# A change to a kernel

A Trainium2 kernel in raw Bass. Each change is traced through the code before it is run; then its result is given, and at the end why.

## The inputs

From the reference program:

~~~python
kernel_name = 'mk_gnn_ffn_d1_gnn_r32_d83b63'
~~~

The reference program's inputs, by name, type and shape:

~~~text
x: float32 [3125, 256]
src: int32 [53125]
dst: int32 [53125]
L0_gnn_W1: float32 [256, 256]
L0_gnn_b1: float32 [256]
L0_gnn_W2: float32 [256, 256]
L0_gnn_b2: float32 [256]
L0_gnn_W_ih: float32 [768, 256]
L0_gnn_b_ih: float32 [768]
L0_gnn_W_hh: float32 [768, 256]
L0_gnn_b_hh: float32 [768]
L0_ffn_Wg: float32 [256, 8]
L0_ffn_bg: float32 [8]
L0_ffn_bias: float32 [8]
L0_ffn_W1: float32 [8, 256, 512]
L0_ffn_b1: float32 [8, 512]
L0_ffn_W2: float32 [8, 512, 256]
L0_ffn_b2: float32 [8, 256]
~~~

## The kernel

This version passes the check below. Parts that the changes do not touch are left out, as marked.

~~~python
from contextlib import ExitStack
import concourse.bass as bass
from concourse import mybir
F32 = mybir.dt.float32
F32R = mybir.dt.float32r
F16 = mybir.dt.float16
F8 = mybir.dt.float8e4
I32 = mybir.dt.int32
U16 = mybir.dt.uint16
U32 = mybir.dt.uint32
ALU = mybir.AluOpType
ACT = mybir.ActivationFunctionType
AX = mybir.AxisListType
P = 128
N = 3125
D = 256
E = 53125
STEPS = 6
DT = D // P
NT = (N + P - 1) // P
NPAD = NT * P
TAIL = N - (NT - 1) * P
G3 = 3 * D
GT = G3 // P
# ... lines 25 to 27 left out
WIN_COL = [t * P for t in WIN_T0]
WIN_LEN = [n * P for n in WIN_TILES]
WIN_LEN[-1] = N + N % 2 - WIN_COL[-1]
SW = 16
NSL = (N + SW - 1) // SW
GROUP = 28
RING = 4
NSL = (NSL + GROUP - 1) // GROUP * GROUP
TURNS = NSL // GROUP
ACOLS = NSL * SW
# ... lines 38 to 40 left out
NB = (E + BE - 1) // BE
CG = (NB + P - 1) // P
CB = (CG + 1) // 2 * P
SLOTS = 3
# ... lines 45 to 49 left out
EARLY = max(u for u in range(USES) if USE_WIN[u] < NW - 1) + 1
FILL_A = sum(USE_WIN[u] < 3 for u in range(USES))
# ... lines 52 to 57 stand in the diff
TILE = 512
TT = TILE // P
MAX_TILES = (2 * N + NX * (TILE - 1)) // TILE
# ... lines 61 to 67 left out
def gnn_ffn(nc, x, src, dst, W1, b1, W2, b2, W_ih, b_ih, W_hh, b_hh, Wg, bg, bias, F1, fb1, F2, fb2, out):
    stack = ExitStack()
    with stack:
        sems = {}
        def sem(name):
            if name not in sems:
                sems[name] = stack.enter_context(nc.semaphore(name))
            return sems[name]
        def allocator(scope):
            return lambda name, shape, dt: scope.enter_context(nc.sbuf_tensor(name, shape, dt))
        sb = allocator(stack)
        bank = [stack.enter_context(nc.psum_tensor(f"bank{i}", [P, 512], F32)) for i in range(8)]
        ident = sb("ident", [P, P], F32)
# ... lines 81 to 95 left out
        cand = ab("cand", [P, NT, NX], F32)
        hot1 = ab("hot1", [P, NT, NX], F32)
# ... lines 98 to 122 stand in the diff
        degree = gb("degree", [P, ACOLS], U16)
        prep = ExitStack()
        pp = allocator(prep)
        xa = pp("xa", [P, NT, D], F32)
        w1n = pp("w1n", [P, DT, D], F32)
        w2n = pp("w2n", [P, DT, D], F32)
        win = pp("win", [P, GT, D], F32)
        whn = pp("whn", [P, GT, D], F32)
        wit = pp("wit", [P, DT, G3], F32)
        e_src = pp("e_src", [P, CG, P], I32)
# ... lines 133 to 144 stand in the diff
        row_t = bb("row_t", [P, CB], F32)
        exact_sum = bb("exact_sum", [P, NT * SW], F32)
        slot_id = bb("slot_id", [P, SLOTS], F32)
# ... lines 148 to 170 left out
        small = bb("small", [P, 16], F32)
        smalli = bb("smalli", [P, 16], I32)
        b1_col = bb("b1_col", [P, DT], F32)
# ... lines 174 to 202 stand in the diff
        slot_of = fb("slot_of", [P, 2, NT], U32)
        tiles_of = fb("tiles_of", [P, NX + 1], I32)
        wg = fb("wg", [P, DT, NX], F32)
# ... lines 206 to 212 stand in the diff
        expo2 = fb("expo2", [P, NT], F32)
        all_ones = fb("all_ones", [P, P], F16)
        before = fb("before", [P, P], F16)
# ... lines 216 to 219 left out
        x1 = fb("x1", [P, NT, D], F32)
        final = ExitStack()
        y_pair = allocator(final)("y_pair", [P, NT, 2, D], F32)
# ... lines 223 to 228 stand in the diff
        ffn.close()
        x1_dram = nc.dram_tensor("x1_scratch", (NPAD, D), F32, kind="Internal").ap()
        slot_in = nc.dram_tensor("slot_in", (SLOT_ROWS, D), F32, kind="Internal").ap()
# ... lines 232 to 244 left out
        def _(sp):
# ... lines 246 to 259 left out
            sp.dma_start(w1n[:], W1.rearrange("(t p) i -> p t i", p=P)).then_inc(inputs, 16)
            sp.dma_start(w2n[:], W2.rearrange("(t p) i -> p t i", p=P)).then_inc(inputs, 16)
            sp.dma_start(win[:], W_ih.rearrange("(t p) i -> p t i", p=P)).then_inc(inputs, 16)
            sp.dma_start(whn[:], W_hh.rearrange("(t p) i -> p t i", p=P)).then_inc(inputs, 16)
# ... lines 264 to 267 left out
            sp.dma_start(xa[0:TAIL, NT - 1, :], x[(NT - 1) * P:N, :]).then_inc(sem("x_in"), 16)
# ... lines 269 to 277 left out
            with sp.If(slow > 0):
                with sp.Fori(0, NSL) as sl:
                    c0 = sp.snap(sl * SW)
# ... lines 281 to 285 left out
                def load_planes(w):
                    n, c0 = WIN_LEN[w], WIN_COL[w]
# ... lines 288 to 366 left out
            pool.wait_ge(sem("var_ready"), 1)
# ... lines 368 to 384 left out
            pool.wait_ge(sem("var_ready"), 2)
# ... lines 386 to 418 left out
        def _(dve):
            chain = [0]
            def link(ins):
                chain[0] += 1
                ins.then_inc(sem("dve_prep"), 1)
                dve.wait_ge(sem("dve_prep"), chain[0])
# ... lines 425 to 446 left out
            last.then_inc(sem("edge_table"), 1)
# ... lines 448 to 477 left out
            last.then_inc(sem("picked"), 1)
            dve.wait_ge(sem("x_in"), 32)
            for t in range(NT):
                last = v.bn_stats(st[:, t, :], xa[:, t, :])
            link(last)
# ... lines 483 to 489 stand in the diff
            link(v.tensor_reduce(small[:, 2:4], b1_col[:].rearrange("p (t a) -> p t a", a=1), AX.X, ALU.add, apply_absolute_value=True))
# ... lines 491 to 545 stand in the diff
                v.tensor_tensor(slot_key[:, h * half_n:(h + 1) * half_n, :], bank[2 + h][:, 0:half_n * SLOTS].rearrange("p (n s) -> p n s", s=SLOTS),
                                slice_off[:, h * half_n:(h + 1) * half_n].rearrange("p (n a) -> p n a", a=1).broadcast_to([P, half_n, SLOTS]), ALU.subtract)
# ... lines 548 to 552 left out
            v.tensor_scalar(deg_key[:], deg_keyi[:].rearrange("p (n a) -> p n a", a=1).broadcast_to([P, NSL * SLOTS, 2]), float(KEY), -1.0, ALU.min, ALU.max).then_inc(sem("slot_tables"), 1)
            for u in range(USES):
                m = min(2, NT - 2 * u) * P
# ... lines 556 to 562 stand in the diff
                dve.wait_ge(sem("hots_full"), GROUP * i + GROUP)
                v.tensor_copy(turn_row[:], slot_row[:].rearrange("p a b -> p (a b)")[:, bass.ds(i * TURN_SLOTS, TURN_SLOTS)]
                              .rearrange("p (n a) -> p n a", a=1).broadcast_to([P, TURN_SLOTS, 2]))
                v.tensor_copy(turn_key[:], slot_key[:].rearrange("p a b -> p (a b)")[:, bass.ds(i * TURN_SLOTS, TURN_SLOTS)]).then_inc(sem("turn_key"), 1)
                dve.wait_ge(sem("turn_key"), i + 1)
                for b in range(GROUP):
                    dve.wait_ge(sem("hot_free"), GROUP * i + (b + 1))
                    if b == GROUP // 2:
                        dve.wait_ge(sem("deg_sum"), i + 1)
                        v.tensor_tensor(deg_hot[:].rearrange("p b s (c two) -> p (b s) c two", two=2),
                                        iota_row[:, 0:SW].rearrange("p (a c two) -> p a c two", a=1, two=2).broadcast_to([P, TURN_SLOTS, SW // 2, 2]),
                                        deg_key[:, bass.ds(i * TURN_SLOTS, TURN_SLOTS), :].rearrange("p n (a two) -> p n a two", a=1)
                                        .broadcast_to([P, TURN_SLOTS, SW // 2, 2]), ALU.is_equal).then_inc(sem("deg_hot"), 1)
# ... lines 576 to 593 left out
            with dve.If(slow > 0):
# ... lines 595 to 607 left out
                for w in range(NW):
                    dve.wait_ge(sem("exact_deg_sum"), w + 1)
# ... lines 610 to 615 stand in the diff
            dve.wait_ge(sem("gate_ops"), LEAD)
            def relu_lo(g, u):
                m = min(2, NT - 2 * u)
                dve.wait_ge(sem("relu_hi"), g + 1)
                v.scalar_tensor_tensor(r_lo[:, 2 * u:2 * u + m, :].rearrange("p t d -> p (t d)"), bank[RELU_BANK[u]][:, 0:m * D], 0.0,
                                       r_hi[:, 2 * u:2 * u + m, :].rearrange("p t d -> p (t d)"), ALU.max, ALU.subtract)\
                 .then_inc(sem("relu_lo"), 1)
            def msg_lo(s, w):
# ... lines 624 to 630 stand in the diff
                h = dve.snap(half(s, w, f)) if not isinstance(s, int) else half(s, w, f)
                mine = h * GATE_OPS + LEAD
# ... lines 633 to 636 left out
                a, z, xn = gate_a[:, 0:n], gate_z[:, 0:n], x_new[:, f, 0:n]
                def op(ins):
                    ins.then_inc(sem("gate_ops"), 1)
# ... lines 640 to 645 left out
                dve.wait_ge(sem("gate_acts"), theirs + 1)
                op(v.scalar_tensor_tensor(a, bank[6][:, 0:n], hn_bias[:, f:f + 1], a, ALU.add, ALU.mult))
                dve.wait_ge(sem("gate_sums"), full + 4)
                dve.wait_ge(sem("gate_ops"), mine + 3)
                op(v.tensor_tensor(a, bank[7][:, 0:n], a, ALU.add))
# ... lines 651 to 667 stand in the diff
            with dve.Fori(0, STEPS) as s:
# ... lines 669 to 683 left out
                gates(s, NW - 1, 1)
# ... lines 685 to 691 stand in the diff
                dve.wait_ge(sem("rows"), u + 1)
                xs = x1[:, 2 * u:2 * u + m, :].rearrange("p t d -> p (t d)")
                v.tensor_tensor(xs, xs, bank[u % 2][:, 0:m * D], ALU.add).then_inc(sem("x1_sum"), 1)
# ... lines 695 to 703 left out
            v.tensor_scalar(rstd2[:], mv2[:, :, 1], 1e-5, None, ALU.add).then_inc(sem("var_ready"), 1)
            dve.wait_ge(sem("gate_in"), 64)
            link(v.tensor_copy(wg_r[0][:], wg[:]))
            v.tensor_tensor(wg_r[1][:], wg[:], wg_r[0][:].bitcast(F32), ALU.subtract).then_inc(sem("wg_split"), 1)
# ... lines 708 to 711 left out
            for t in range(NT):
                v.tensor_scalar(x1[:, t, :], x1[:, t, :], mv2[:, t, 0:1], rstd2[:, t:t + 1], ALU.subtract, ALU.mult)\
                 .then_inc(sem("x1_norm"), 1)
# ... lines 715 to 723 stand in the diff
            def over_tiles(row):
                return row[:].rearrange("p (a e) -> p a e", a=1).broadcast_to([P, NT, NX])
# ... lines 726 to 739 left out
            v.tensor_tensor(top[:, 2, :], top[:, 1, :], top[:, 0, :], ALU.subtract).then_inc(sem("top_diff"), 1)
# ... lines 741 to 768 left out
            for c in range(CHUNKS):
                dve.wait_ge(sem("chunk_hi"), c + 1)
                hi, lo = chunk_dst(c)
                src_ = raw[c % 4][:] if c % 4 < DT else raw[c % 4][:].rearrange("p (t d) -> p t d", t=2)
                v.tensor_tensor(lo, src_, hi.bitcast(F32), ALU.subtract).then_inc(sem("chunk_lo"), 1)
            def split_tile(turn):
                dve.wait_ge(sem("xt_hi2"), turn)
                for f in range(DT):
                    v.tensor_tensor(xt_lo[:, f, :], bank[4 + f][:], xt_hi[:, f, :].bitcast(F32), ALU.subtract).then_inc(sem("xt_split"), 1)
# ... lines 778 to 782 left out
            for e in range(NX):
                tiles = dve.value_load(tiles_of[0:1, e:e + 1], min_val=0, max_val=MAX_TILES)
                with dve.If(tiles > 0):
                    with dve.Fori(0, tiles):
                        n = dve.snap(done)
                        for h in range(HT):
# ... lines 789 to 792 left out
                            v.tensor_tensor(h_lo[:, h, :], act_h[h % 2][:], h_hi[:, h, :].bitcast(F32), ALU.subtract).then_inc(sem("h_lo"), 1)
                        split_tile(n + 2)
                        dve.wait_ge(sem("y_stored"), 16 * n + 1)
                        for j in range(2):
                            dve.wait_ge(sem("y_sums"), 2 * n + (j + 3))
                            v.tensor_tensor(slot_y[:, 2 * j:2 * j + 2, :], bank[6 + j][:].rearrange("p (t d) -> p t d", t=2),
                                            out_bias[:, e:e + 1, :].broadcast_to([P, 2, D]), ALU.add).then_inc(sem("y_ready"), 1)
                        dve.reg_add(done, done, 1)
            dve.wait_ge(sem("x1_in"), 16)
            for t in range(NT):
# ... lines 803 to 805 left out
                v.scalar_tensor_tensor(x1[0:m, t, :], y_pair[0:m, t, 0, :], top[0:m, 4, t:t + 1], x1[0:m, t, :], ALU.mult, ALU.add).then_inc(sem("first_summed"), 1)
                dve.wait_ge(sem("first_summed"), t + 1)
                v.scalar_tensor_tensor(x1[0:m, t, :], y_pair[0:m, t, 1, :], top[0:m, 5, t:t + 1], x1[0:m, t, :], ALU.mult, ALU.add).then_inc(sem("summed"), 1)
        @block.scalar
        def _(act):
            a = nc.scalar
            act.wait_ge(sem("w_tr"), 1)
# ... lines 813 to 824 stand in the diff
                a.activation(x_hi[:, :, 2 * P * u:2 * P * u + m], bank[6 + u % 2][:, 0:DT * m].rearrange("p (t n) -> p t n", t=DT),
                             ACT.Copy).then_inc(sem("xt_hi"), 1)
            with act.Fori(0, TURNS) as i:
                for b in range(GROUP):
# ... lines 829 to 832 left out
                    a.activation(stage[b // 2 % 2][:, :, (b % 2) * SW:(b % 2 + 1) * SW], bank[b % RING][:, 0:NT * SW].rearrange("p (q c) -> p q c", c=SW),
                                 ACT.Copy, saturate=False, accum_out=over_turn[:, b:b + 1]).then_inc(sem("stage_full"), 1)
                act.wait_ge(sem("stage_full"), GROUP * i + (GROUP + RING))
                a.activation(over[:, bass.ds(GROUP * i, GROUP)], over_turn[:], ACT.Copy).then_inc(sem("over_kept"), 1)
                act.wait_ge(sem("over_kept"), i + 1)
                act.wait_ge(sem("deg_sum"), i + 2)
                a.activation(degree[:, bass.ds(i * (GROUP * SW), GROUP * SW)], bank[6][:, 0:GROUP * SW], ACT.Copy).then_inc(sem("deg_done"), 1)
            slow = read_slow_flag(act)
            with act.If(slow > 0):
                with act.Fori(0, NSL) as sl:
# ... lines 843 to 845 left out
                    a.activation(exact_part[0][:], bank[0][:, 0:NT * SW], ACT.Copy).then_inc(sem("exact_hi"), 1)
                act.wait_ge(sem("exact_deg_sum"), NW)
                act.wait_ge(sem("exact_stored"), EXACT_STORED)
            act.wait_ge(sem("stage_free"), NSL // 2 + 2)
# ... lines 850 to 854 left out
            def msg_hi(s, w):
                n = WIN_LEN[w]
                if w:
# ... lines 858 to 874 stand in the diff
                a.activation(x_hi[:, :, c0:c0 + n], x_new[:, :, 0:n], ACT.Copy).then_inc(sem("state_hi"), 1)
# ... lines 876 to 895 left out
            def logit_rows(g):
                n = min(4, NT - 4 * g) * P
                act.wait_ge(sem("logits_t"), g + 1)
                a.activation(logit_t[:, g * 4 * P:g * 4 * P + n], bank[6 + g % 2][0:NX, 0:n], ACT.Copy).then_inc(sem("logit_rows"), 1)
# ... lines 900 to 906 stand in the diff
            for g in range(LG - 2, LG):
# ... lines 908 to 910 left out
            for c in range(CHUNKS):
                act.wait_ge(sem(f"chunk_in{c % 4}"), 16 * (c // 4 + 1))
                hi, lo = chunk_dst(c)
                src_ = raw[c % 4][:] if c % 4 < DT else raw[c % 4][:].rearrange("p (t d) -> p t d", t=2)
                a.activation(hi, src_, ACT.Copy).then_inc(sem("chunk_hi"), 1)
# ... lines 916 to 925 left out
            for e in range(NX):
                tiles = act.value_load(tiles_of[0:1, e:e + 1], min_val=0, max_val=MAX_TILES)
                with act.If(tiles > 0):
                    with act.Fori(0, tiles):
                        n = act.snap(done)
                        act.wait_ge(sem("y_sums"), 2 * n + 2)
                        for h in range(HT):
                            i = e * HT + h
                            act.wait_ge(sem("h_sums"), HT * n + (h + 1))
                            a.activation(h_hi[:, h, :], bank[h][:], ACT.Relu, bias=hid_bias[:, i:i + 1]).then_inc(sem("h_hi"), 1)
# ... lines 936 to 938 left out
        def _(pe):
            mm = nc.tensor.matmul
# ... lines 941 to 954 left out
            pe.wait_ge(sem("edge_table"), 1)
# ... lines 956 to 958 left out
            pe.wait_ge(sem("w1_scaled"), 1)
            for t in range(DT):
# ... lines 961 to 968 stand in the diff
                if j >= 2:
                    pe.wait_ge(sem("wit_ready"), j - 1)
# ... lines 971 to 1003 stand in the diff
                    for g in range(CG):
                        last = mm(bank[(2 - 2 * i) + h][:, 0:half_n], e_f[i][:, g, :], picked[:, g, h * half_n:(h + 1) * half_n],
# ... lines 1006 to 1017 left out
            pe.wait_ge(sem("w_lo"), 9)
            pe.wait_ge(sem("slot_tables"), 1)
            pe.wait_ge(sem("state_lo"), NW)
            for name, n in (("stage_full", RING), ("hot_free", 2), ("hots_full", GROUP), ("stage_free", 2), ("deg_sum", 1), ("deg_done", 1)):
                mm(bank[5][:, 0:2], ones_h[:], ones_h[:, 0:2], start=True, stop=True).then_inc(sem(name), n)
            with pe.Fori(0, TURNS) as i:
                for b in range(GROUP):
                    pe.wait_ge(sem("stage_full"), GROUP * i + (b + 1))
                    pe.wait_ge(sem("hots_full"), GROUP * i + (b + GROUP + 1))
                    for s in range(SLOTS):
                        k = (b % 2) * SLOTS + s
                        ins = mm(bank[b % RING][:, 0:NT * SW], hot_row[b // 2 % 2][:, b % 2, s, :], hot_key[k][:], start=s == 0, stop=s == SLOTS - 1)
                    ins.then_inc(sem("slice_full"), 1)
                    mm(bank[5][:, 0:2], ones_h[:], ones_h[:, 0:2], start=True, stop=True).then_inc(sem("hot_free"), 1)
# ... lines 1032 to 1036 left out
            pe.wait_ge(sem("stage_free"), NSL // 2 + 2)
            pe.wait_ge(sem("more"), 1)
            mm(bank[3][0:1, 0:1], more[:, SL_T + 1:SL_T + 2], ones_f[:, 0:1], start=True, stop=True).then_inc(sem("slow_sum"), 1)
            pe.wait_ge(sem("deg_done"), TURNS + 1)
            slow = read_slow_flag(pe)
            with pe.If(slow > 0):
                for name in ("exact_stored", "exact_hi", "chunk_used"):
                    mm(bank[5][:, 0:2], ones_h[:], ones_h[:, 0:2], start=True, stop=True).then_inc(sem(name), 1)
# ... lines 1045 to 1047 left out
                with pe.Fori(0, NSL) as sl:
# ... lines 1049 to 1058 left out
                    mm(bank[5][:, 0:2], ones_h[:], ones_h[:, 0:2], start=True, stop=True).then_inc(sem("exact_full"), 1)
# ... lines 1060 to 1069 left out
            def relu_sum(t, u):
# ... lines 1071 to 1074 left out
                if not isinstance(t, int) and RELU_BANK[u] < 2 and before_it < 0:
                    pe.wait_ge(sem("msg_lo"), half(t, 0, 0))
# ... lines 1077 to 1083 stand in the diff
                        for xs, ws in ((x_hi, w1t[0]), (x_hi, w1t[1]), (x_lo, w1t[0])):
                            last = mm(o[:, k * D:(k + 1) * D], xs[:, t, n0:n0 + P], ws[:, t, :], start=False,
                                      stop=True, skip_group_check=True)
                last.then_inc(sem("relu_sums"), 1)
            def messages(s, w, f, q0, q1, exact):
                n, c0 = WIN_LEN[w], WIN_COL[w]
# ... lines 1090 to 1099 left out
            def gates(s, w, f):
                n, c0 = WIN_LEN[w], WIN_COL[w]
                if f == 0:
                    pe.wait_ge(sem("msg_lo"), half(s, w, 2))
                for k, (b, parts) in enumerate(((4, (("h", f), ("m", f))), (5, (("h", 2 + f), ("m", 2 + f))),
                                                (6, (("h", 4 + f),)), (7, (("m", 4 + f),)))):
                    todo = []
                    for what, o in parts:
                        for t in range(DT):
# ... lines 1109 to 1115 stand in the diff
                    for i, (wgt, mov) in enumerate(todo):
                        last = mm(bank[b][:, 0:n], wgt, mov, start=i == 0, stop=i == len(todo) - 1)
# ... lines 1118 to 1121 left out
            def all_steps(exact):
                with pe.Fori(0, STEPS) as s:
# ... lines 1124 to 1136 stand in the diff
                        messages(s, w, 0, 0, NT, exact)
                        gates(s, w - 1, 0)
# ... lines 1139 to 1153 left out
            pe.wait_ge(sem("ident_r"), 1)
# ... lines 1155 to 1168 left out
            nc.tensor.transpose(bank[5][:, 0:BLOCKS], hid_bias_rows[:], ident[0:BLOCKS, 0:BLOCKS]).then_inc(sem("hid_bias_t"), 1)
            pe.wait_ge(sem("wg_split"), 1)
            def logits_of(g):
                n = min(4, NT - 4 * g) * P
                pe.wait_ge(sem("x2t_lo"), min(2 * g + 2, USES))
                if g >= 2:
# ... lines 1175 to 1181 stand in the diff
                last.then_inc(sem("logits_t"), 1)
            for u in range(USES):
                m = min(2, NT - 2 * u)
                pe.wait_ge(sem("x1_norm"), 2 * u + m)
                if u >= 2:
                    pe.wait_ge(sem("x2t_lo"), u - 1)
# ... lines 1188 to 1203 left out
            mm(bank[6][:, NT * NX:2 * NT * NX], all_ones[:], sel, start=False, stop=True, skip_group_check=True).then_inc(sem("earlier"), 1)
# ... lines 1205 to 1212 left out
            for name, n in (("h_lo", HT), ("y_sums", 2), ("y_ready", 2), ("y_stored", 1)):
                mm(bank[5][:, 0:2], all_ones[:], before[:, 0:2], start=True, stop=True).then_inc(sem(name), n)
# ... lines 1215 to 1260 left out
~~~

## The check

Each version is built for the chip and then run in the instruction-level simulator with its race detector on. The run must end, and the outputs must be finite and agree with the reference within bounds. A version can fail by a data race, a semaphore race, a deadlock, NaN or inf, wrong values, a read of memory that it has not written, or a refusal by the build. The simulator fills memory that was never written with NaN and refuses most reads of bytes that still belong to an earlier tile.

## Change 1, to the kernel above

~~~diff
--- before.py
+++ after.py
@@ -52,6 +52,8 @@
 FILL_B = EARLY
 RELU_BANK = [(2, 3, 0, 1)[u % 4] if u < EARLY else 2 + (u - EARLY + 1) % 2 for u in range(USES)]
 GATE_OPS = 9
+XS = 16.0
+DEG_BITS = 9
 NX = 8
 HID = 512
 HT = HID // P
@@ -98,25 +100,18 @@
         hot2 = ab("hot2", [P, NT, NX], F32)
         chosen = ab("chosen", [P, NT, NX], F16)
         tile_scope.close()
-        edge_scope = ExitStack()
-        eb = allocator(edge_scope)
-        e_tmp = eb("e_tmp", [P, CG, P], I32)
-        diag = eb("diag", [P, 2, CG, P], F32)
-        lim_b = eb("lim_b", [P, 2, CG * P], F32)
-        block_id = eb("block_id", [P, CG * P], F32)
-        mask = eb("mask", [P, CG * P], F32)
-        picked = eb("picked", [P, CG, NSL * SLOTS], F32)
-        edge_scope.close()
-        x_hi = sb("x_hi", [P, DT, NPAD], F32R)
-        x_lo = sb("x_lo", [P, DT, NPAD], F32R)
+        x_hi = sb("x_hi", [P, DT, NPAD], F16)
+        x_lo = sb("x_lo", [P, DT, NPAD], F16)
         slow_flag = sb("slow_flag", [1, 1], I32)
         gnn = ExitStack()
         gb = allocator(gnn)
-        w1t = [gb(f"w1t_{p}", [P, DT, D], F32R) for p in ("hi", "lo")]
-        wct = [gb(f"wct_{p}", [P, DT, G3], F32R) for p in ("hi", "lo")]
-        wht = [gb(f"wht_{p}", [P, DT, G3], F32R) for p in ("hi", "lo")]
-        b1_rows = gb("b1_rows", [P, D], F32R)
-        ones_r = gb("ones_r", [P, P], F32R)
+        w1t = [gb(f"w1t_{p}", [P, DT, D], F16) for p in ("hi", "lo")]
+        wct = [gb(f"wct_{p}", [P, DT, G3], F16) for p in ("hi", "lo")]
+        wht = [gb(f"wht_{p}", [P, DT, G3], F16) for p in ("hi", "lo")]
+        b1_rows = gb("b1_rows", [P, D], F16)
+        ones_h = gb("ones_h", [P, P], F16)
+        gate_unit = gb("gate_unit", [P, GT], F32)
+        msg_unit = gb("msg_unit", [P, 1], F32)
         gate_bias = gb("gate_bias", [P, GT], F32)
         hn_bias = gb("hn_bias", [P, DT], F32)
         deg_w = gb("deg_w", [P, GT], F32)
@@ -133,12 +128,31 @@
         e_dst = pp("e_dst", [P, CG, P], I32)
         e_f = [pp(f"e_f{i}", [P, CG, P], F32) for i in range(3)]
         lim = pp("lim", [P, 2, CG], F32)
+        wcn = pp("wcn", [P, GT, D], F32)
+        e_tmp = pp("e_tmp", [P, CG, P], I32)
         prep.close()
         adj_scope = ExitStack()
         planes_scope = ExitStack()
         planes = allocator(planes_scope)("planes", [P, 2, NT, 512], F16)
         planes_scope.close()
         adj = allocator(adj_scope)("adj", [P, NT, ACOLS], F8)
+        edge_scope = ExitStack()
+        eb = allocator(edge_scope)
+        diag = eb("diag", [P, 2, CG, P], F32)
+        lim_b = eb("lim_b", [P, 2, CG * P], F32)
+        block_id = eb("block_id", [P, CG * P], F32)
+        mask = eb("mask", [P, CG * P], F32)
+        picked = eb("picked", [P, CG, NSL * SLOTS], F32)
+        edge_scope.close()
+        steps = ExitStack()
+        ss = allocator(steps)
+        r_hi = ss("r_hi", [P, NT, D], F16)
+        r_lo = ss("r_lo", [P, NT, D], F16)
+        m_hi = ss("m_hi", [P, 2, DT, 512], F16)
+        m_lo = ss("m_lo", [P, 2, DT, 512], F16)
+        gate_a = ss("gate_a", [P, 512], F32)
+        gate_z = ss("gate_z", [P, 512], F32)
+        x_new = ss("x_new", [P, DT, 512], F32)
         bs = ExitStack()
         bb = allocator(bs)
         key_t = bb("key_t", [P, CB], F32)
@@ -174,29 +188,23 @@
         b2_col = bb("b2_col", [P, DT], F32)
         bih_col = bb("bih_col", [P, GT], F32)
         bhh_col = bb("bhh_col", [P, GT], F32)
-        b1_diag = bb("b1_diag", [P, 2, D], F32)
+        col_diag = bb("col_diag", [P, 2 * DT, P], F32)
+        peak = bb("peak", [P, 2, GT], F32)
+        gate_mul = bb("gate_mul", [P, 2, GT], F32)
         st = bb("st", [P, NT, 6], F32)
         mv = bb("mv", [P, NT, 2], F32)
         rstd = bb("rstd", [P, NT], F32)
         expo = bb("expo", [P, NT], F32)
-        ones_h = bb("ones_h", [P, P], F16)
         ones_f = bb("ones_f", [P, P], F32)
         more = bb("more", [P, SL_T + 2], F32)
         bs.close()
-        steps = ExitStack()
-        ss = allocator(steps)
-        r_hi = ss("r_hi", [P, NT, D], F16)
-        r_lo = ss("r_lo", [P, NT, D], F16)
-        m_hi = ss("m_hi", [P, DT, 512], F32R)
-        m_lo = ss("m_lo", [P, DT, 512], F32R)
-        gate_a = ss("gate_a", [P, 512], F32)
-        gate_z = ss("gate_z", [P, 512], F32)
-        x_new = ss("x_new", [P, DT, 512], F32)
         steps.close()
         adj_scope.close()
         gnn.close()
         ffn = ExitStack()
         fb = allocator(ffn)
+        fb("above_tiles", [P, DT, NPAD], F16)
+        fb("above_tiles2", [P, 128], F32)
         f1w_hi = fb("f1w_hi", [P, DT, NX, HID], F32R)
         hid_bias = fb("hid_bias", [P, BLOCKS], F32)
         top = fb("top", [P, 6, NT], F32)
@@ -206,7 +214,7 @@
         bg_b = fb("bg_b", [P, 2, NX], F32)
         hid_bias_rows = fb("hid_bias_rows", [BLOCKS, P], F32)
         wg_r = [fb(f"wg_{p}", [P, DT, NX], F32R) for p in ("hi", "lo")]
-        ident_r = fb("ident_r", [P, P], F32R)
+        ident_r = fb("ident_r", [P, P], F16)
         st2 = fb("st2", [P, NT, 6], F32)
         mv2 = fb("mv2", [P, NT, 2], F32)
         rstd2 = fb("rstd2", [P, NT], F32)
@@ -223,6 +231,7 @@
         final.close()
         logit_scope = ExitStack()
         logit_t = allocator(logit_scope)("logit_t", [NX, NPAD], F32)
+        x2_hi, x2_lo = (allocator(logit_scope)(f"x2_{p}", [P, DT, NPAD], F32R) for p in ("hi", "lo"))
         logit_scope.close()
         f1w = [f1w_hi, fb("f1w_lo", [P, DT, NX, HID], F32R)]
         f2w = [fb(f"f2w_{p}", [P, HT, NX, D], F32R) for p in ("hi", "lo")]
@@ -483,7 +492,7 @@
             for t in range(NT):
                 last = v.bn_aggr(mv[:, t, :], st[:, t, :])
             link(last)
-            v.tensor_scalar(rstd[:], mv[:, :, 1], 1e-5, None, ALU.add).then_inc(sem("var_ready"), 1)
+            v.tensor_scalar(rstd[:], mv[:, :, 1], 1e-5, XS ** -2, ALU.add, ALU.mult).then_inc(sem("var_ready"), 1)
             dve.wait_ge(inputs, INPUTS)
             for t in range(DT):
                 link(v.tensor_reduce(small[:, t:t + 1], w1n[:, t, :], AX.X, ALU.add, apply_absolute_value=True))
@@ -491,55 +500,56 @@
             link(v.scalar_tensor_tensor(small[:, 4:6], small[:, 0:2], 16.0, small[:, 2:4], ALU.mult, ALU.add))
             link(v.tensor_scalar(smalli[:, 0:2], small[:, 4:6].bitcast(I32), 0xFF << 23, None, ALU.bitwise_and))
             link(v.tensor_scalar(smalli[:, 0:2], smalli[:, 0:2], float(20 << 23), None, ALU.max))
-            link(v.tensor_scalar(smalli[:, 2:4], smalli[:, 0:2], -1.0, float(268 << 23), ALU.mult, ALU.add))
-            link(v.tensor_scalar(smalli[:, 4:6], smalli[:, 0:2], float(-(14 << 23)), None, ALU.add))
+            link(v.tensor_scalar(smalli[:, 2:4], smalli[:, 0:2], -1.0, float(264 << 23), ALU.mult, ALU.add))
+            link(v.tensor_scalar(smalli[:, 4:6], smalli[:, 0:2], float(-((14 - DEG_BITS) << 23)), None, ALU.add))
             sc = smalli[:].bitcast(F32)
             for t in range(DT):
-                link(v.tensor_scalar(w1n[:, t, :], w1n[:, t, :], sc[:, 2 + t:3 + t], None, ALU.mult))
-                link(v.tensor_scalar(small[:, 6 + t:7 + t], b1_col[:, t:t + 1], sc[:, 2 + t:3 + t], None, ALU.mult))
+                v.tensor_scalar(w1n[:, t, :], w1n[:, t, :], sc[:, 2 + t:3 + t], None, ALU.mult)
+                link(v.tensor_scalar(small[:, 6 + t:7 + t], b1_col[:, t:t + 1], sc[:, 2 + t:3 + t], XS, ALU.mult, ALU.mult))
             for t in range(DT):
-                for h in range(DT):
-                    if h == t:
-                        link(v.tensor_scalar(b1_diag[:, t, h * P:(h + 1) * P], ident[:], small[:, 6 + t:7 + t], None, ALU.mult))
-                    else:
-                        link(v.memset(b1_diag[:, t, h * P:(h + 1) * P], 0.0))
-            link(v.memset(ones_h[:], 1.0))
-            link(v.tensor_copy(ones_r[:], ones_h[:]))
-            v.memset(b1_rows[:].bitcast(F32), 0.0).then_inc(sem("w1_scaled"), 1)
+                v.tensor_scalar(col_diag[:, t, :], ident[:], small[:, 6 + t:7 + t], None, ALU.mult)
+                v.tensor_scalar(col_diag[:, DT + t, :], ident[:], sc[:, 4 + t:5 + t], None, ALU.mult)
+            v.memset(ones_h[:], 1.0)
+            v.memset(msg_unit[:], 2.0 ** -DEG_BITS)
+            link(v.memset(b1_rows[:], 0.0))
+            v.tensor_reduce(peak[:, 0, :], whn[:], AX.X, ALU.max, apply_absolute_value=True).then_inc(sem("w1_scaled"), 1)
             v.tensor_tensor(gate_bias[:, 0:4], bih_col[:, 0:4], bhh_col[:, 0:4], ALU.add)
             v.tensor_copy(gate_bias[:, 4:6], bih_col[:, 4:6])
-            v.tensor_copy(hn_bias[:], bhh_col[:, 4:6])
             dve.wait_ge(sem("rstd_ready"), 1)
             for t in range(NT):
                 v.tensor_scalar(xa[:, t, :], xa[:, t, :], mv[:, t, 0:1], rstd[:, t:t + 1], ALU.subtract, ALU.mult)\
                  .then_inc(sem("x_norm"), 1)
-            dve.wait_ge(sem("w_hi"), 1)
-            v.tensor_tensor(w1t[1][:], bank[4][:].rearrange("p (t j) -> p t j", t=DT), w1t[0][:].bitcast(F32), ALU.subtract).then_inc(sem("w_lo"), 1)
             dve.wait_ge(sem("w_tr"), 2)
+            link(v.tensor_tensor(w2n[:], w2n[:], bank[5][:, D:2 * D].rearrange("p (a j) -> p a j", a=1).broadcast_to([P, DT, D]), ALU.mult))
             v.tensor_copy(b1_rows[0:1, :], bank[5][0:1, 0:D])
             link(v.tensor_copy(b1_rows[32:33, :], bank[5][32:33, 0:D]))
-            v.tensor_tensor(b1_rows[32:33, :], bank[5][32:33, 0:D], b1_rows[32:33, :].bitcast(F32), ALU.subtract).then_inc(sem("b1_done"), 1)
-            for j in range(4):
-                t, c = j // 2, j % 2
-                dve.wait_ge(sem("w_tr"), 3 + j)
-                v.tensor_copy(wit[:, t, c * 384:(c + 1) * 384], bank[6 + j % 2][:, 0:384]).then_inc(sem("wit_ready"), 1)
-            for j in range(4):
-                t, c = j // 2, j % 2
-                dve.wait_ge(sem("w_hi"), 2 + j)
-                v.tensor_tensor(wht[1][:, t, c * 384:(c + 1) * 384], bank[j % 2][:, 0:384],
-                                wht[0][:, t, c * 384:(c + 1) * 384].bitcast(F32), ALU.subtract).then_inc(sem("w_lo"), 1)
-            dve.wait_ge(sem("w_tr"), 11)
-            v.tensor_copy(deg_w[:], bank[2][:, 0:GT])
-            for j in range(4):
-                t, c = j // 2, j % 2
-                dve.wait_ge(sem("w_tr"), 12 + j)
-                if j:
-                    dve.wait_ge(sem("w_lo"), 5 + j)
-                ins = v.tensor_scalar(e_f[2][:].rearrange("p g e -> p (g e)")[:, 0:384], bank[4 + j % 2][:, 0:384], sc[:, 4 + t:5 + t], None, ALU.mult)
-                ins.then_inc(sem("wc_scaled"), 1)
-                dve.wait_ge(sem("w_hi"), 6 + j)
-                v.tensor_tensor(wct[1][:, t, c * 384:(c + 1) * 384], e_f[2][:].rearrange("p g e -> p (g e)")[:, 0:384],
-                                wct[0][:, t, c * 384:(c + 1) * 384].bitcast(F32), ALU.subtract).then_inc(sem("w_lo"), 1)
+            v.tensor_tensor(b1_rows[32:33, :], bank[5][32:33, 0:D], b1_rows[32:33, :], ALU.subtract).then_inc(sem("b1_done"), 1)
+            dve.wait_ge(sem("w_hi"), 1)
+            v.tensor_tensor(w1t[1][:], bank[4][:].rearrange("p (t j) -> p t j", t=DT), w1t[0][:], ALU.subtract).then_inc(sem("w_lo"), 1)
+            for c in range(3):
+                dve.wait_ge(sem("wc_sums"), c + 1)
+                last = v.tensor_reduce(peak[:, 1, 2 * c:2 * c + 2], bank[4 + c][:].rearrange("p (o j) -> p o j", o=2), AX.X, ALU.max, apply_absolute_value=True)
+            link(last)
+            link(v.scalar_tensor_tensor(peak[:, 0, :], peak[:, 0, :], 1.0 / XS, peak[:, 1, :], ALU.mult, ALU.max))
+            link(v.tensor_scalar(peak[:, 0, :].bitcast(I32), peak[:, 0, :].bitcast(I32), 0xFF << 23, None, ALU.bitwise_and))
+            link(v.tensor_scalar(peak[:, 0, :].bitcast(I32), peak[:, 0, :].bitcast(I32), float(101 << 23), None, ALU.max))
+            v.tensor_scalar(gate_mul[:, 0, :].bitcast(I32), peak[:, 0, :].bitcast(I32), -1.0, float(268 << 23), ALU.mult, ALU.add)
+            v.tensor_scalar(gate_mul[:, 1, :].bitcast(I32), peak[:, 0, :].bitcast(I32), -1.0, float(264 << 23), ALU.mult, ALU.add)
+            link(v.tensor_scalar(gate_unit[:].bitcast(I32), peak[:, 0, :].bitcast(I32), float(-(14 << 23)), None, ALU.add))
+            for c in range(3):
+                v.tensor_tensor(whn[:, 2 * c:2 * c + 2, :], whn[:, 2 * c:2 * c + 2, :],
+                                gate_mul[:, 1, 2 * c:2 * c + 2].rearrange("p (o a) -> p o a", a=1).broadcast_to([P, 2, D]), ALU.mult).then_inc(sem("wh_scaled"), 1)
+                v.tensor_tensor(wcn[:, 2 * c:2 * c + 2, :], bank[4 + c][:].rearrange("p (o j) -> p o j", o=2),
+                                gate_mul[:, 0, 2 * c:2 * c + 2].rearrange("p (o a) -> p o a", a=1).broadcast_to([P, 2, D]), ALU.mult).then_inc(sem("wc_scaled"), 1)
+            v.tensor_tensor(hn_bias[:], bhh_col[:, 4:6], gate_mul[:, 0, 4:6], ALU.mult)
+            dve.wait_ge(sem("deg_w"), 1)
+            v.tensor_tensor(deg_w[:], bank[2][:, 0:GT], gate_mul[:, 0, :], ALU.mult).then_inc(sem("deg_w_done"), 1)
+            for i, wt in enumerate((wht, wct)):
+                for j in range(4):
+                    t, c = j // 2, j % 2
+                    dve.wait_ge(sem("w_hi"), 2 + 4 * i + j)
+                    v.tensor_tensor(wt[1][:, t, c * 384:(c + 1) * 384], bank[4 * i + j % 2][:, 0:384],
+                                    wt[0][:, t, c * 384:(c + 1) * 384], ALU.subtract).then_inc(sem("w_lo"), 1)
             dve.wait_ge(sem("slot_sums"), 1)
             half_n = NSL // 2
             for h in range(2):
@@ -556,7 +566,7 @@
                 dve.wait_ge(sem("xt_hi"), u + 1)
                 ins = v.tensor_tensor(x_lo[:, :, 2 * P * u:2 * P * u + m],
                                       bank[6 + u % 2][:, 0:DT * m].rearrange("p (t n) -> p t n", t=DT),
-                                      x_hi[:, :, 2 * P * u:2 * P * u + m].bitcast(F32), ALU.subtract)
+                                      x_hi[:, :, 2 * P * u:2 * P * u + m], ALU.subtract)
                 ins.then_inc(*((sem("xt_lo"), 1) if u < USES - 1 else (sem("state_lo"), NW)))
             dve.wait_ge(sem("slot_tables"), 1)
             with dve.Fori(0, TURNS) as i:
@@ -610,6 +620,17 @@
                     v.tensor_copy(degree[:, WIN_COL[w]:WIN_COL[w] + WIN_LEN[w]], bank[4 + w % 4][:, 0:WIN_LEN[w]]).then_inc(sem("exact_deg_done"), 1)
                 dve.wait_ge(sem("exact_deg_done"), NW)
                 dve.wait_ge(sem("exact_stored"), EXACT_STORED)
+                link(v.tensor_reduce(small[:, 0:1], degree[:, 0:N], AX.X, ALU.max))
+                link(v.tensor_scalar(smalli[:, 0:1], small[:, 0:1].bitcast(I32), 0xFF << 23, None, ALU.bitwise_and))
+                link(v.tensor_scalar(smalli[:, 0:1], smalli[:, 0:1], -1.0, float(253 << 23), ALU.mult, ALU.add))
+                link(v.tensor_scalar(msg_unit[:].bitcast(I32), smalli[:, 0:1], float((127 - DEG_BITS) << 23), None, ALU.min))
+                link(v.tensor_scalar(small[:, 0:1], msg_unit[:], 2.0 ** DEG_BITS, None, ALU.mult))
+                link(v.tensor_scalar(smalli[:, 0:1], small[:, 0:1].bitcast(I32), -1.0, float(254 << 23), ALU.mult, ALU.add))
+                for i in range(2):
+                    v.tensor_scalar(wht[i][:], wht[i][:], small[:, 0:1], None, ALU.mult)
+                v.tensor_scalar(deg_w[:], deg_w[:], small[:, 0:1], None, ALU.mult)
+                v.tensor_scalar(hn_bias[:], hn_bias[:], small[:, 0:1], None, ALU.mult)
+                link(v.tensor_scalar(gate_unit[:], gate_unit[:], smalli[:, 0:1].bitcast(F32), None, ALU.mult))
             v.memset(x_new[:, 0, 0:2], 0.0).then_inc(sem("gate_ops"), LEAD)
             dve.wait_ge(sem("stage_free"), NSL // 2 + 2)
             dve.wait_ge(sem("deg_done"), TURNS + 1)
@@ -624,7 +645,7 @@
                 for f in range(DT):
                     n = WIN_LEN[w]
                     dve.wait_ge(sem("msg_hi"), half(s, w, f) + 1)
-                    v.tensor_tensor(m_lo[:, f, 0:n], bank[2 * (w % 2) + f][:, 0:n], m_hi[:, f, 0:n].bitcast(F32), ALU.subtract)\
+                    v.scalar_tensor_tensor(m_lo[:, w % 2, f, 0:n], bank[2 * (w % 2) + f][:, 0:n], msg_unit[:, 0:1], m_hi[:, w % 2, f, 0:n], ALU.mult, ALU.subtract)\
                      .then_inc(sem("msg_lo"), 1)
             def gates(s, w, f):
                 n, c0 = WIN_LEN[w], WIN_COL[w]
@@ -651,17 +672,17 @@
                 dve.wait_ge(sem("gate_ops"), mine + 4)
                 op(v.scalar_tensor_tensor(a, dg, deg_w[:, 4 + f:5 + f], a, ALU.mult, ALU.add))
                 dve.wait_ge(sem("gate_acts"), theirs + 3)
-                op(v.tensor_tensor(xn, x_hi[:, f, c0:c0 + n].bitcast(F32), a, ALU.subtract))
+                op(v.scalar_tensor_tensor(xn, a, -XS, x_hi[:, f, c0:c0 + n], ALU.mult, ALU.add))
                 dve.wait_ge(sem("gate_ops"), mine + 6)
-                op(v.tensor_tensor(xn, xn, x_lo[:, f, c0:c0 + n].bitcast(F32), ALU.add))
+                op(v.tensor_tensor(xn, xn, x_lo[:, f, c0:c0 + n], ALU.add))
                 dve.wait_ge(sem("gate_ops"), mine + 7)
                 op(v.tensor_tensor(xn, xn, z, ALU.mult))
                 dve.wait_ge(sem("gate_ops"), mine + 8)
-                op(v.tensor_tensor(xn, xn, a, ALU.add))
+                op(v.scalar_tensor_tensor(xn, a, XS, xn, ALU.mult, ALU.add))
             def state_lo(s, w):
                 n, c0 = WIN_LEN[w], WIN_COL[w]
                 dve.wait_ge(sem("state_hi"), NW * s + w + 1)
-                v.tensor_tensor(x_lo[:, :, c0:c0 + n], x_new[:, :, 0:n], x_hi[:, :, c0:c0 + n].bitcast(F32), ALU.subtract)\
+                v.tensor_tensor(x_lo[:, :, c0:c0 + n], x_new[:, :, 0:n], x_hi[:, :, c0:c0 + n], ALU.subtract)\
                  .then_inc(sem("state_lo"), 1)
             for u in range(FILL_B):
                 relu_lo(u, u)
@@ -685,7 +706,7 @@
                 state_lo(s, NW - 1)
             dve.wait_ge(sem("state_lo"), NW * (STEPS + 1))
             dve.wait_ge(sem("relu_lo"), USES * STEPS + FILL_B)
-            v.tensor_copy(ident_r[:], ident[:]).then_inc(sem("ident_r"), 1)
+            v.tensor_scalar(ident_r[:], ident[:], 1.0 / XS, None, ALU.mult).then_inc(sem("ident_r"), 1)
             dve.wait_ge(sem("x_again"), 32)
             for u in range(USES):
                 m = min(2, NT - 2 * u)
@@ -715,9 +736,9 @@
             for u in range(USES):
                 m = min(2, NT - 2 * u) * P
                 dve.wait_ge(sem("x2t_hi"), u + 1)
-                v.tensor_tensor(x_lo[:, :, 2 * P * u:2 * P * u + m],
+                v.tensor_tensor(x2_lo[:, :, 2 * P * u:2 * P * u + m],
                                 bank[2 + u % 2][:, 0:DT * m].rearrange("p (t n) -> p t n", t=DT),
-                                x_hi[:, :, 2 * P * u:2 * P * u + m].bitcast(F32), ALU.subtract).then_inc(sem("x2t_lo"), 1)
+                                x2_hi[:, :, 2 * P * u:2 * P * u + m].bitcast(F32), ALU.subtract).then_inc(sem("x2t_lo"), 1)
             dve.wait_ge(sem("logits"), 1)
             dve.wait_ge(sem("iotas"), 10)
             lg = bank[4][:, 0:NT * NX].rearrange("p (t e) -> p t e", e=NX)
@@ -813,12 +834,13 @@
             a.activation(w1t[0][:], bank[4][:].rearrange("p (t j) -> p t j", t=DT), ACT.Copy).then_inc(sem("w_hi"), 1)
             for j in range(4):
                 t, c = j // 2, j % 2
-                act.wait_ge(sem("w_tr"), 7 + j)
-                a.activation(wht[0][:, t, c * 384:(c + 1) * 384], bank[j % 2][:, 0:384], ACT.Copy).then_inc(sem("w_hi"), 1)
-            for j in range(4):
-                t, c = j // 2, j % 2
-                act.wait_ge(sem("wc_scaled"), 1 + j)
-                a.activation(wct[0][:, t, c * 384:(c + 1) * 384], e_f[2][:].rearrange("p g e -> p (g e)")[:, 0:384], ACT.Copy).then_inc(sem("w_hi"), 1)
+                act.wait_ge(sem("w_tr"), 3 + j)
+                a.activation(wit[:, t, c * 384:(c + 1) * 384], bank[6 + j % 2][:, 0:384], ACT.Copy).then_inc(sem("wit_ready"), 1)
+            for i, wt in enumerate((wht, wct)):
+                for j in range(4):
+                    t, c = j // 2, j % 2
+                    act.wait_ge(sem("w_tr"), 7 + 4 * i + j)
+                    a.activation(wt[0][:, t, c * 384:(c + 1) * 384], bank[4 * i + j % 2][:, 0:384], ACT.Copy).then_inc(sem("w_hi"), 1)
             for u in range(USES):
                 m = min(2, NT - 2 * u) * P
                 act.wait_ge(sem("xt"), u + 1)
@@ -858,17 +880,17 @@
                     act.wait_ge(sem("gate_sums"), half(s, w, 0) * 4)
                 for f in range(DT):
                     act.wait_ge(sem("msg_sums"), half(s, w, f) + 1)
-                    a.activation(m_hi[:, f, 0:n], bank[2 * (w % 2) + f][:, 0:n], ACT.Copy).then_inc(sem("msg_hi"), 1)
+                    a.activation(m_hi[:, w % 2, f, 0:n], bank[2 * (w % 2) + f][:, 0:n], ACT.Copy, scale=msg_unit[:, 0:1]).then_inc(sem("msg_hi"), 1)
             def gates(s, w, f):
                 n = WIN_LEN[w]
                 mine = half(s, w, f) * 3
                 theirs = half(s, w, f) * GATE_OPS + LEAD
                 act.wait_ge(sem("gate_ops"), theirs + 1)
-                a.activation(gate_a[:, 0:n], gate_a[:, 0:n], ACT.Sigmoid, bias=gate_bias[:, f:f + 1]).then_inc(sem("gate_acts"), 1)
+                a.activation(gate_a[:, 0:n], gate_a[:, 0:n], ACT.Sigmoid, bias=gate_bias[:, f:f + 1], scale=gate_unit[:, f:f + 1]).then_inc(sem("gate_acts"), 1)
                 act.wait_ge(sem("gate_ops"), theirs + 2)
-                a.activation(gate_z[:, 0:n], gate_z[:, 0:n], ACT.Sigmoid, bias=gate_bias[:, 2 + f:3 + f]).then_inc(sem("gate_acts"), 1)
+                a.activation(gate_z[:, 0:n], gate_z[:, 0:n], ACT.Sigmoid, bias=gate_bias[:, 2 + f:3 + f], scale=gate_unit[:, 2 + f:3 + f]).then_inc(sem("gate_acts"), 1)
                 act.wait_ge(sem("gate_ops"), theirs + 5)
-                a.activation(gate_a[:, 0:n], gate_a[:, 0:n], ACT.Tanh, bias=gate_bias[:, 4 + f:5 + f]).then_inc(sem("gate_acts"), 1)
+                a.activation(gate_a[:, 0:n], gate_a[:, 0:n], ACT.Tanh, bias=gate_bias[:, 4 + f:5 + f], scale=gate_unit[:, 4 + f:5 + f]).then_inc(sem("gate_acts"), 1)
             def state_hi(s, w):
                 n, c0 = WIN_LEN[w], WIN_COL[w]
                 act.wait_ge(sem("gate_ops"), half(s, w, 2) * GATE_OPS + LEAD)
@@ -900,7 +922,7 @@
             for u in range(USES):
                 m = min(2, NT - 2 * u) * P
                 act.wait_ge(sem("x2t"), u + 1)
-                a.activation(x_hi[:, :, 2 * P * u:2 * P * u + m], bank[2 + u % 2][:, 0:DT * m].rearrange("p (t n) -> p t n", t=DT),
+                a.activation(x2_hi[:, :, 2 * P * u:2 * P * u + m], bank[2 + u % 2][:, 0:DT * m].rearrange("p (t n) -> p t n", t=DT),
                              ACT.Copy).then_inc(sem("x2t_hi"), 1)
                 if u % 2 and u > 1:
                     logit_rows(u // 2 - 1)
@@ -961,8 +983,8 @@
                 for h in range(DT):
                     last = nc.tensor.transpose(bank[4][:, t * D + h * P:t * D + (h + 1) * P], w1n[:, h, t * P:(t + 1) * P], ident[:])
             last.then_inc(sem("w_tr"), 1)
-            for t in range(DT):
-                last = mm(bank[5][:, 0:D], ones_f[:], b1_diag[:, t, :], start=t == 0, stop=t == DT - 1)
+            for t in range(2 * DT):
+                last = mm(bank[5][:, t * P:(t + 1) * P], ones_f[:], col_diag[:, t, :], start=t == 0, stop=True, skip_group_check=True)
             last.then_inc(sem("w_tr"), 1)
             for j in range(4):
                 t, c = j // 2, j % 2
@@ -971,33 +993,33 @@
                 for o in range(3):
                     last = nc.tensor.transpose(bank[6 + j % 2][:, o * P:(o + 1) * P], win[:, 3 * c + o, t * P:(t + 1) * P], ident[:])
                 last.then_inc(sem("w_tr"), 1)
-            pe.wait_ge(sem("edge_table"), 1)
-            for j in range(4):
-                t, c = j // 2, j % 2
-                if j >= 2:
-                    pe.wait_ge(sem("w_lo"), j)
-                for o in range(3):
-                    last = nc.tensor.transpose(bank[j % 2][:, o * P:(o + 1) * P], whn[:, 3 * c + o, t * P:(t + 1) * P], ident[:])
-                last.then_inc(sem("w_tr"), 1)
             pe.wait_ge(sem("wit_ready"), 4)
+            pe.wait_ge(sem("b1_done"), 1)
+            pe.wait_ge(sem("w_lo"), 1)
+            for c in range(3):
+                for o in range(2):
+                    for m in range(DT):
+                        last = mm(bank[4 + c][:, o * D:(o + 1) * D], wit[:, m, (2 * c + o) * P:(2 * c + o + 1) * P], w2n[:, m, :],
+                                  start=o == 0 and m == 0, stop=True, skip_group_check=True)
+                last.then_inc(sem("wc_sums"), 1)
             pe.wait_ge(sem("bound_col"), 1)
             for o in range(GT):
                 for t in range(DT):
                     last = mm(bank[2][:, o:o + 1], wit[:, t, o * P:(o + 1) * P], b2_col[:, t:t + 1], start=t == 0, stop=t == DT - 1)
-            last.then_inc(sem("w_tr"), 1)
-            for j in range(4):
-                t, c = j // 2, j % 2
-                if j == 0:
-                    pe.wait_ge(sem("w_lo"), 1)
-                    pe.wait_ge(sem("b1_done"), 1)
-                if j >= 2:
-                    pe.wait_ge(sem("wc_scaled"), j - 1)
-                for m in range(DT):
-                    last = mm(bank[4 + j % 2][:, 0:384], w2n[:, m, t * P:(t + 1) * P], wit[:, m, c * 384:(c + 1) * 384],
-                              start=m == 0, stop=m == DT - 1)
-                last.then_inc(sem("w_tr"), 1)
+            last.then_inc(sem("deg_w"), 1)
+            pe.wait_ge(sem("edge_table"), 1)
+            for i, (wn, ready) in enumerate(((whn, "wh_scaled"), (wcn, "wc_scaled"))):
+                for j in range(4):
+                    t, c = j // 2, j % 2
+                    pe.wait_ge(sem(ready), 3)
+                    if j >= 2:
+                        pe.wait_ge(sem("w_lo"), 4 * i + j)
+                    for o in range(3):
+                        last = nc.tensor.transpose(bank[4 * i + j % 2][:, o * P:(o + 1) * P], wn[:, 3 * c + o, t * P:(t + 1) * P], ident[:])
+                    last.then_inc(sem("w_tr"), 1)
             pe.wait_ge(sem("picked"), 1)
-            pe.wait_ge(sem("w_lo"), 6)
+            pe.wait_ge(sem("w_lo"), 5)
+            pe.wait_ge(sem("deg_w_done"), 1)
             half_n = NSL // 2 * SLOTS
             for i in range(2):
                 for h in range(2):
@@ -1077,7 +1099,7 @@
                 pe.wait_ge(sem("state_lo"), NW * t + USE_WIN[u] + 1)
                 o = bank[RELU_BANK[u]]
                 for k in range(m):
-                    last = mm(o[:, k * D:(k + 1) * D], ones_r[:], b1_rows[:], start=k == 0, stop=False, skip_group_check=True)
+                    last = mm(o[:, k * D:(k + 1) * D], ones_h[:], b1_rows[:], start=k == 0, stop=False, skip_group_check=True)
                 for k in range(m):
                     n0 = (2 * u + k) * P
                     for t in range(DT):
@@ -1109,7 +1131,7 @@
                             if what == "h":
                                 hi, lo, wt = x_hi[:, t, c0:c0 + n], x_lo[:, t, c0:c0 + n], wht
                             else:
-                                hi, lo, wt = m_hi[:, t, 0:n], m_lo[:, t, 0:n], wct
+                                hi, lo, wt = m_hi[:, w % 2, t, 0:n], m_lo[:, w % 2, t, 0:n], wct
                             wh, wl = (wt[i][:, t, o * P:(o + 1) * P] for i in range(2))
                             todo += [(wh, hi), (wh, lo), (wl, hi)]
                     pe.wait_ge(sem("gate_ops"), half(s, w, f) * GATE_OPS + (k + 1))
@@ -1124,13 +1146,13 @@
                     for u in range(FILL_B, EARLY):
                         relu_sum(s, u)
                     pe.wait_ge(sem("relu_lo"), USES * s + EARLY)
-                    mm(bank[0][:, 0:2], ones_r[:], b1_rows[:, 0:2], start=True, stop=True)
+                    mm(bank[0][:, 0:2], ones_h[:], b1_rows[:, 0:2], start=True, stop=True)
                     messages(s, 0, 0, 0, late, exact)
                     messages(s, 0, 1, 0, late, exact)
                     for u in range(EARLY, USES):
                         relu_sum(s, u)
                     pe.wait_ge(sem("relu_lo"), USES * s + USES)
-                    mm(bank[3][:, 0:2], ones_r[:], b1_rows[:, 0:2], start=True, stop=True)
+                    mm(bank[3][:, 0:2], ones_h[:], b1_rows[:, 0:2], start=True, stop=True)
                     messages(s, 0, 0, late, NT, exact)
                     messages(s, 0, 1, late, NT, exact)
                     for w in range(1, NW):
@@ -1175,7 +1197,7 @@
                     pe.wait_ge(sem("logit_rows"), g - 1)
                 k = 0
                 for t in range(DT):
-                    for xs in (x_hi, x_lo):
+                    for xs in (x2_hi, x2_lo):
                         for ws in wg_r:
                             last = mm(bank[6 + g % 2][0:NX, 0:n], ws[:, t, :], xs[:, t, g * 4 * P:g * 4 * P + n], start=k == 0, stop=k == 7)
                             k += 1
~~~

### Trace

**1. The diff, in order.**
- Constants XS=16, DEG_BITS=9.
- `edge_scope` moves from under `x_hi` to above `adj`; `e_tmp` and a new `wcn` go to `prep`. `x_hi/x_lo`, `w1t/wct/wht` and `b1_rows` become F16; `ones_h`, F16 already, moves from `bs` to `gnn` in place of `ones_r`; `gate_unit` and `msg_unit` are new.
- `steps` is allocated before `bs`; `m_hi/m_lo` gain a `w % 2` index. `col_diag`, `peak`, `gate_mul` are new.
- `ffn` gets two spacers; `ident_r` is F16; `x2_hi/x2_lo` join `logit_scope`.
- DVE: new scales, `peak` exponents, `wh_scaled`, `wc_scaled`, `deg_w_done`; slow-path rescaling; gate arithmetic with XS.
- ACT: `wit` copies, `wht/wct` from banks 0,1/4,5, pointer scales.
- PE: `col_diag` into bank 5, `wc_sums` in banks 4..6, `deg_w`, transposes, `x2` logits.

**2. Constants.** NT=25, NPAD=3200, GT=6, NSL=196, TURNS=7. `e_src` is [P, CG, P]; with 64 edges a block, NB=831 and CG=7. BE itself is left out.

**3. Prep and edge bytes.** Prep: 25600 + 2048 + 2048 + 6144 + 6144 + 6144 + 3584 + 3584 + 10752 + 56 + 6144 + 3584 = 75832, inside `adj` (25*3136 = 78400). Edge: 7168 + 7168 + 3584 + 3584 + 16464 = 37968. It now lies beneath `steps` (41984), and so never reaches `bs`.
Can `steps` be written while `picked` is read? PE reads `picked` in the slot matmuls, before any `relu_sum`. ACT writes `r_hi` after the relu sums, and the Trainium skill, under TensorE, says matmuls start and complete in program order. DVE's own uses precede `picked`. Closed.

**4. Peak of the gnn scope.** x pair 25600, weights and small buffers about 21484, `adj` 78400, `steps` 25600+8192+8192 = 41984: about 167.5 kB under `bs`. The old stack reached 51200+36560+78400+46080 = 212240 with the old `steps`, close to the limit of about 208 KiB. `bs` now has about 45 kB. Its old bound was about 46 kB, and b1_diag and ones_h (2304) leave while 2144 enter. The full list is left out, so the sum cannot be formed; the visible members are far smaller. A small residue of risk remains.

**5. FFN scope.** x pair 25600 + spacers 13312 + f1w_hi 32768 + x1 25600 + f1w_lo and f2w 98304 = 195584, against 207872 before without spacers. It shrinks. `tile_scope` now has 38912 bytes beneath `f1w_hi` instead of 51200; its list is left out, so that fit is unverified.

**6. x2 under the weights.** From the logit base: logit_t 0..12800, x2_hi ..38400, x2_lo ..64000. f1w_lo 0..32768, f2w_hi 32768..65536. Could ACT overwrite x2 with `f2w_hi`? The chunk loop follows `for g in range(LG - 2, LG):`, and `logit_rows` has `act.wait_ge(sem("logits_t"), g + 1)`, so the last PE read of x2 is over. DVE's chunk writes follow `dve.wait_ge(sem("logits"), 1)`. Closed.

**7. Scaling of w1.** (var+eps)/256 to the power -1/2 gives 16 rstd. |x| is at most 16, so stored x is at most 256. The w1 factor is 2^10/E, with E the power of two of 16*sum|w1|+|b1|; b1 gets the extra XS. The product is 2^14/E times the true value, below 2^15. No F16 overflow.
Message: times 2^-9. The normal path holds at most 3 slots of 128 edges in a slice, so degree is at most 384 < 512. w2 takes E*2^-5; 2^5/E * E*2^-5 = 1. Scales agree.

**8. Bank 5 by `col_diag`.** t=0 has start, t=1..3 have start=False on disjoint columns. The PSUM page: start clears the bank's bits, and a later matmul onto a clear bit overwrites. Columns 0..255 carry b1, 256..511 the w2 scale. DVE waits `w_tr` 2, scales `w2n` over its input columns, writes b1 hi at row 0 and residual at row 32. `link(v.memset(b1_rows...))` precedes. Closed.

**9. `w_tr`, `wit_ready`, `w_hi`, `w_lo`.** w_tr: 1 w1, 2 diagonals, 3..6 wit, 7..10 wht, 11..14 wct. ACT waits 3+j and 7+4i+j: 3, 6, 7, 10, 11, 14. Matches. PE at j=2 waits wit_ready 1, at j=3 waits 2: banks 6, 7 drained. w_hi: 1, 2..5, 6..9; DVE waits 2+4i+j. w_lo totals 1+4+4=9, as `pe.wait_ge(sem("w_lo"), 9)` needs. PE reuse: i=0 j=2 waits 2 (first wht), i=1 j=2 waits 6 (first wct). Right.

**10. Banks 4..6 for `wc_sums`.** Bank 4: w_lo 1. Bank 5: b1_done. Bank 6: wit_ready 4. The three waits stand before the matmuls. Within a bank, start at o=0,m=0; m=1 adds, o=1,m=0 overwrites clear bits, o=1,m=1 adds. Result is W_ih@W2 with rows on partitions, so `peak` is per gate row. wct transposes into 4, 5 wait `wc_scaled` 3, after all DVE reads. Closed.

**11. Bank 2.** Is `deg_w` written too early, now that the edge_table wait follows it? PE already waits edge_table before `w1_scaled`, and `bound_col` stays. Slot sums reuse bank 2 after `deg_w_done`, banks 0,1 after w_lo 5 (=1+4). Closed.

**12. Cycle?** DVE needs wc_sums; PE needs b1_done and w_lo 1, both earlier on DVE. DVE needs deg_w; PE needs bound_col, whose incrementer is left out; no printed DVE or ACT line between the old and new positions supplies it. DVE then needs w_hi 2, ACT w_tr 7, PE wh_scaled 3, issued before on DVE. No cycle in the printed lines.

**13. Gate scale.** peak = max(|wh|/16, |wc|). S = 2^(141-e), so both weights stay below 2^15; wh gets S/16 against 16h, wc gets S. gate_unit = 2^(e-141) = 1/S. hn_bias and deg_w take S; gate_bias is added unscaled after the scale in the activation. Floor e=101 keeps S at 2^40, finite in fp32. Right.

**14. Update.** xn = x_hi - 16a, plus x_lo, times z, plus 16a: 16 times the GRU update. GATE_OPS stays 9 and the op count is unchanged. ident_r = 1/16 is exact in F16, and both matmul operands are F16. The rows lines are left out.

**15. Pointer scales and slow path.** ACTIVATE takes a [128,1] scale (ScalarE page), also with Copy as the printed lines use it; the builder's view is unknown. `scalar_tensor_tensor` has one PSUM tensor input, with a pointer scalar. `msg_unit` is memset early, in the slow branch rewritten before `relu_lo`; messages wait `relu_lo`, so ACT is ordered. The slow factor f multiplies msg_unit, wht, deg_w, hn_bias, and gate_unit takes 1/f: consistent. PE reads `wht` after `gate_ops`, incremented after that branch.

**16. Weighing.** No printed line gives a fault. The riskiest new access is the reuse of banks 4..6 and 2 in the weight preparation, closed by `b1_done`, `w_lo`, `wit_ready`, `edge_table`, `wc_scaled` and `deg_w_done`. F16 pairs keep about 22 bits. What remains are the unseen space sum, the tile scope and left-out uses. The forecast is that it passes.

Verdict before the run: it passes the check (chance of passing: 77 in 100).

### Result

The version deadlocked.

~~~text
DeadlockException: Deadlock detected!
simulate(): machine quiescent with 36 timeline(s) still parked — deadlock:
  core 0 I-210: parked on SemWait { wait: SyncWait { sync_type: semaphore, id: 122, ant_name: Some("logits"), wait_mode: sem_ge_imm, wait_value: Some(1), wait_reg: None }, receive_overhead_ns: 0 }
  core 0 I-2467: parked on SemWait { wait: SyncWait { sync_type: semaphore, id: 161, ant_name: Some("dve_prep"), wait_mode: sem_ge_imm, wait_value: Some(65), wait_reg: None }, receive_overhead_ns: 7 }
  core 0 I-4036: parked on SemWait { wait: SyncWait { sync_type: semaphore, id: 233, ant_name: Some("x2t"), wait_mode: sem_ge_imm, wait_value: Some(1), wait_reg: None }, receive_overhead_ns: 8 }
[cut]
~~~

## Why change 1 failed

Another version passed the same check. Against the failing version (the hunks that bear on the fault; one other is left out):

~~~diff
--- before.py
+++ after.py
@@ -620,17 +619,22 @@
                     v.tensor_copy(degree[:, WIN_COL[w]:WIN_COL[w] + WIN_LEN[w]], bank[4 + w % 4][:, 0:WIN_LEN[w]]).then_inc(sem("exact_deg_done"), 1)
                 dve.wait_ge(sem("exact_deg_done"), NW)
                 dve.wait_ge(sem("exact_stored"), EXACT_STORED)
-                link(v.tensor_reduce(small[:, 0:1], degree[:, 0:N], AX.X, ALU.max))
-                link(v.tensor_scalar(smalli[:, 0:1], small[:, 0:1].bitcast(I32), 0xFF << 23, None, ALU.bitwise_and))
-                link(v.tensor_scalar(smalli[:, 0:1], smalli[:, 0:1], -1.0, float(253 << 23), ALU.mult, ALU.add))
-                link(v.tensor_scalar(msg_unit[:].bitcast(I32), smalli[:, 0:1], float((127 - DEG_BITS) << 23), None, ALU.min))
-                link(v.tensor_scalar(small[:, 0:1], msg_unit[:], 2.0 ** DEG_BITS, None, ALU.mult))
-                link(v.tensor_scalar(smalli[:, 0:1], small[:, 0:1].bitcast(I32), -1.0, float(254 << 23), ALU.mult, ALU.add))
+                slow_chain = [0]
+                def slow_link(ins):
+                    slow_chain[0] += 1
+                    ins.then_inc(sem("slow_prep"), 1)
+                    dve.wait_ge(sem("slow_prep"), slow_chain[0])
+                slow_link(v.tensor_reduce(small[:, 0:1], degree[:, 0:N], AX.X, ALU.max))
+                slow_link(v.tensor_scalar(smalli[:, 0:1], small[:, 0:1].bitcast(I32), 0xFF << 23, None, ALU.bitwise_and))
+                slow_link(v.tensor_scalar(smalli[:, 0:1], smalli[:, 0:1], -1.0, float(253 << 23), ALU.mult, ALU.add))
+                slow_link(v.tensor_scalar(msg_unit[:].bitcast(I32), smalli[:, 0:1], float((127 - DEG_BITS) << 23), None, ALU.min))
+                slow_link(v.tensor_scalar(small[:, 0:1], msg_unit[:], 2.0 ** DEG_BITS, None, ALU.mult))
+                slow_link(v.tensor_scalar(smalli[:, 0:1], small[:, 0:1].bitcast(I32), -1.0, float(254 << 23), ALU.mult, ALU.add))
                 for i in range(2):
                     v.tensor_scalar(wht[i][:], wht[i][:], small[:, 0:1], None, ALU.mult)
                 v.tensor_scalar(deg_w[:], deg_w[:], small[:, 0:1], None, ALU.mult)
                 v.tensor_scalar(hn_bias[:], hn_bias[:], small[:, 0:1], None, ALU.mult)
-                link(v.tensor_scalar(gate_unit[:], gate_unit[:], smalli[:, 0:1].bitcast(F32), None, ALU.mult))
+                slow_link(v.tensor_scalar(gate_unit[:], gate_unit[:], smalli[:, 0:1].bitcast(F32), None, ALU.mult))
             v.memset(x_new[:, 0, 0:2], 0.0).then_inc(sem("gate_ops"), LEAD)
             dve.wait_ge(sem("stage_free"), NSL // 2 + 2)
             dve.wait_ge(sem("deg_done"), TURNS + 1)
~~~

The added slow-path rescaling calls `link(...)` seven times inside `with dve.If(slow > 0):`. `link` runs `chain[0] += 1` in Python while the kernel is built. It emits `ins.then_inc(sem("dve_prep"), 1)` and a wait for the absolute value `chain[0]`. If the branch is skipped at run time, those seven increments never happen, yet the count stays seven higher. The next `link` after the branch therefore waits for seven more than DVE can have reached.

The message shows this: `dve_prep` parked at 65. Likely the parked call is the first link after the branch, which would leave the semaphore at 58. DVE is then likely stopped before `x1_norm`, so PE never produces `x2t`, where another parked instruction waits, and `logits` never comes.

The printed hunk of the repair cures it. `slow_link` has its own `slow_chain` and `slow_prep`, incremented and waited on only inside the branch, so a skipped branch leaves `dve_prep` consistent. With the branch taken, the failing count would also balance (not run).

The rule comes from the code: a build-time counter must match run-time increments on every path that reaches a later wait for that counter. A chip would hang too, since the Trainium skill on debugging hangs names unsatisfiable semaphore waits as a cause.

The trace in hindsight. Step 15 went wrong. It found the factor f "consistent", and never ran the skipped branch. Its silent assumption was that `link` is safe anywhere on DVE. The printed definition, `chain[0] += 1` followed by `dve.wait_ge(sem("dve_prep"), chain[0])`, together with `with dve.If(slow > 0):` and the later `link(v.tensor_copy(wg_r[0][:], wg[:]))`, shows the imbalance of seven.

Step 12 looked for a cycle among the weight-preparation waits and stopped there. Its local result is not contradicted, but it never covered `dve_prep`, and this hang needs no cycle. Step 1 reduced the hunk to "slow-path rescaling" and lost the seven calls. Step 16's "No printed line gives a fault" is therefore false.

The byte sums of step 5 recount correctly. Step 4 has a false number that does not bear on the hang: the old `steps` members sum to 25600 + 8192 + 8192 = 41984 bytes, not 46080, so the old stack with `steps` reached 208144, not 212240.

To carry over. When a change adds calls to a helper that counts semaphore increments at build time, check whether they sit inside a run-time `If`. Then evaluate the first later wait on that semaphore with the branch skipped as well as taken.
